# A change to a kernel

A Trainium2 kernel in raw Bass. Each change is traced through the code before it is run; then its result is given, and at the end why.

## The inputs

From the reference program:

~~~python
kernel_name = 'mk_cond_resid_d4_seqx_r4_8e9143'
~~~

The reference program's inputs, by name, type and shape:

~~~text
x: float32 [16, 256, 256]
itok_B_0_7: int32 [16]
condB_zX: float32 [16]
condB_zY: float32 [16]
condB_zR: float32 [16]
fside_BxSxS_0: float32 [16, 256, 256]
itok_B_18_1004: int32 [16]
itok_B_0_2: int32 [16]
L0_cond_weight: float32 [8, 256, 256]
L0_cond_bias: float32 [8, 256]
L2_cond_Wq: float32 [256, 256]
L2_cond_bq: float32 [256]
L2_cond_Wk: float32 [256, 256]
L2_cond_bk: float32 [256]
L2_cond_Wv: float32 [256, 256]
L2_cond_bv: float32 [256]
L2_cond_Wo: float32 [256, 256]
L2_cond_bo: float32 [256]
L2_cond_b_prev: float32 [1, 1, 256]
L2_cond_b_self: float32 [1, 1, 256]
L3_cond_wi: float32 [5, 256, 1024]
L3_cond_wo: float32 [5, 1024, 256]
L3_cond_swi: float32 [2, 256, 1024]
L3_cond_swo: float32 [2, 1024, 256]
L3_cond_g1: float32 [768, 256]
L3_cond_g2: float32 [256, 3]
~~~

## The kernel

This version passes the check below. Parts that the changes do not touch are left out, as marked.

~~~python
from contextlib import ExitStack
import numpy as np
import concourse.bass as bass
from concourse import mybir
ALU = mybir.AluOpType
ACT = mybir.ActivationFunctionType
F32 = mybir.dt.float32
F32R = mybir.dt.float32r
BF16 = mybir.dt.bfloat16
F16 = mybir.dt.float16
I32 = mybir.dt.int32
AX_X = mybir.AxisListType.X
P = 128
B = 16
S = 256
D = 256
C = D // P
H = 16
DH = D // H
SCALE = 1.0 / DH ** 0.5
HALF = H // 2
F = 1024
FC = F // P
NE = 3
CHOSEN = 2
STEPS = 4
LSTEPS = NE * STEPS
VW = 3 * DH + 1
ROWS_MAX = 3 * DH + 1
# ... lines 30 to 55 stand in the diff
        return
    eng.wait_ge(sem, value)
def build(nc, x, side, seq_len, subject, label, z, w0, b0, wqkvo, vecs, bv, wi, wo, swi, swo,
          g1, g2, consts, iota, out):
    with ExitStack() as ctx:
        def sb(name, shape, dt=F32):
            return ctx.enter_context(nc.sbuf_tensor(name, shape, dt))
        def bank(name):
            return ctx.enter_context(nc.psum_tensor(name, [P, 512], F32))
        def sem(name):
            return ctx.enter_context(nc.semaphore(name))
# ... lines 67 to 76 left out
        vec = sb("vec", [P, C, NVEC])
# ... lines 78 to 84 left out
        label_sb = sb("label_sb", [1, B], I32)
# ... lines 86 to 88 left out
        b0_sb = sb("b0_sb", [P, C])
        z_sb = sb("z_sb", [P, 3])
# ... lines 91 to 97 stand in the diff
        s_lo = sb("s_lo", [P, C, S], F32R)
        p_hi = sb("p_hi", [P, C, S], F32R)
        p_lo = sb("p_lo", [P, C, S], F32R)
# ... lines 101 to 108 stand in the diff
        x3_lo = sb("x3_lo", [P, C, S], F32R)
        q_rows = sb("q_rows", [P, HALF, S], F32R)
        k_rows = sb("k_rows", [P, HALF, S], F32R)
        v_self = sb("v_self", [P, C, D])
        v_cols = sb("v_cols", [P, C, H, VW], BF16)
        s_self = sb("s_self", [P, C, H])
        s_max = sb("s_max", [P, C, H])
# ... lines 116 to 128 stand in the diff
        mask_dram = nc.dram_tensor("mask_scratch", (B, S), F32R, kind="Internal").ap()
        front_bank = [bank("front0"), bank("front1")]
        pv_bank = [bank("pv0"), bank("pv1")]
# ... lines 132 to 138 left out
        rows_set = sem("rows_set")
# ... lines 140 to 145 left out
        filled = sem("filled")
        freed_act = sem("freed_act")
        freed_dve = sem("freed_dve")
        hi_done = sem("hi_done")
        x1_split = sem("x1_split")
        x2_split = sem("x2_split")
# ... lines 152 to 157 stand in the diff
        v_split = sem("v_split")
# ... lines 159 to 169 stand in the diff
        hid_filled = sem("hid_filled")
        hid_hi_done = sem("hid_hi_done")
# ... lines 172 to 177 left out
        logits_read = sem("logits_read")
        gate_exp = sem("gate_exp")
# ... lines 180 to 186 stand in the diff
            return t[:, :].rearrange("p (c t) -> p c t", c=C)
        def wait_filled(eng, i, name):
            wait(eng, filled, NU, i, USE[name] + 1)
        def wait_freed_dve(eng, i, name):
# ... lines 191 to 196 stand in the diff
            return w_in, w_out
        block = ctx.enter_context(nc.Block())
        @block.sync
        def _(sp):
            def load_x(b):
                sp.dma_start(x_nat[:, :, :], x[bass.ds(b, 1)].rearrange("o (n p) d -> p (o n) d", p=P)).then_inc(x_in, 16)
            def load_s(b):
                sp.dma_start(s_nat[:, :, :], side[bass.ds(b, 1)].rearrange("o (n p) d -> p (o n) d", p=P)).then_inc(s_in, 16)
            def chooser(row, b, count):
                return sp.value_load(row[0:1, bass.ds(b, 1)], min_val=0, max_val=count - 1)
# ... lines 207 to 211 left out
            def load_wi(kind):
                sp.dma_start(raw[:, :].rearrange("p (k f) -> p k f", k=C),
                             wi[bass.ds(kind, 1)].rearrange("o (k p) f -> p (o k) f", p=P)).then_inc(raw_in, 16)
            def load_wo(kind):
                sp.dma_start(raw[:, :].rearrange("p (f d) -> p f d", d=D),
                             wo[bass.ds(kind, 1)].rearrange("o (f p) d -> p (o f) d", p=P)).then_inc(raw_in, 16)
            def load_shared(n):
                if n % 2 == 0:
                    sp.dma_start(raw[:, :].rearrange("p (k f) -> p k f", k=C),
                                 swi[n // 2].rearrange("(k p) f -> p k f", p=P)).then_inc(raw_in, 16)
                else:
# ... lines 223 to 237 stand in the diff
                    load_w0(who)
                elif name == "sT":
                    wait_filled(sp, i, "sT")
                    load_s(nxt)
                    if first:
                        sp.wait_ge(w_split, 1)
# ... lines 244 to 261 stand in the diff
                    load_small(nxt, who)
                    wait_freed_dve(sp, i, "kp")
# ... lines 264 to 283 stand in the diff
                    load_wi(kind)
            def store(j):
                wait(sp, out_copied, C, j, C)
                sp.dma_start(out[bass.ds(j, 1)].rearrange("o (n p) d -> p (o n) d", p=P), out_nat[:, :, :]).then_inc(stored, 16)
            sp.dma_start(subject_sb[:, :], subject).then_inc(consts_in, 16)
            sp.dma_start(label_sb[:, :], label).then_inc(consts_in, 16)
# ... lines 290 to 299 left out
            sp.dma_start(e_out[:, 0, :, :].rearrange("p c t -> p (c t)"), consts[:, P:5 * P]).then_inc(consts_in, 16)
            sp.dma_start(head_ones[:, :], consts[:, 5 * P:5 * P + C * H]).then_inc(consts_in, 16)
            sp.dma_start(iota_sb[:, :], iota).then_inc(consts_in, 16)
            sp.dma_start(len_sb[:, :], seq_len).then_inc(consts_in, 16)
            sp.dma_start(bv_row[:, :], bv.to_broadcast([P, D])).then_inc(consts_in, 16)
# ... lines 305 to 307 left out
            sp.dma_start(mask_dram.bitcast(F32), mask_rows[:, :].bitcast(F32)).then_inc(stored, 16)
            sp.wait_ge(stored, 16)
# ... lines 310 to 315 stand in the diff
                for name in BOTH:
                    if name == "out1":
# ... lines 318 to 320 left out
            kind = chooser(label_sb, B - 1, wo.shape[0])
            wait(sp, w_split, 2, B - 1, 5)
            load_wo(kind)
            store(B - 1)
            sp.wait_ge(x_in, 16 * (B + 1))
# ... lines 326 to 330 left out
        def _(pe):
# ... lines 332 to 335 left out
            def linear(n):
                return (lin_hi[:, n, :].rearrange("p (k f) -> p k f", k=C),
                        lin_lo[:, n, :].rearrange("p (k f) -> p k f", k=C))
            def feature_major(psum, w, a_hi, a_lo):
                for c in range(C):
                    for k in range(C):
                        last = product(psum[:, c * S:(c + 1) * S], w[0][:, k, c * P:(c + 1) * P],
                                       w[1][:, k, c * P:(c + 1) * P], a_hi[:, k, :], a_lo[:, k, :], k == 0, k == C - 1)
                return last
# ... lines 345 to 350 left out
            def transposed(psum, src):
                for c in range(C):
                    for t in range(C):
                        last = nc.tensor.transpose(psum[:, c * S + t * P:c * S + (t + 1) * P],
                                                   src[:, t, c * P:(c + 1) * P], ident[:, :])
                return last
            def open_bank(i, name):
                u, turn = USE[name] - 2, i
                if u < 0:
                    u, turn = u + NU, i - 1
# ... lines 361 to 382 stand in the diff
                if name == "xT":
                    wait(pe, x_in, 16, i, 16)
# ... lines 385 to 399 left out
                elif name == "lap":
                    wait(pe, x1_split, 1, i, 1)
                    for c in range(C):
                        acc = psum[:, c * S:(c + 1) * S]
# ... lines 404 to 417 left out
                elif name == "kp":
                    wait(pe, x2_split, 1, i, 1)
                    last = feature_major(psum, linear(1), x_hi, x_lo)
                elif name == "vp":
                    last = token_major(psum, linear(2), x_hi, x_lo)
# ... lines 423 to 430 stand in the diff
                                                k_rows[at:at + ROWS_MAX, slot, :], start=True, stop=True)
                elif name == "mT":
                    wait(pe, max_done, 1, i, 1)
                    for t in range(C):
                        last = nc.tensor.transpose(psum[0:H, t * P:(t + 1) * P], s_max[:, t, :], ident[:, :])
# ... lines 436 to 455 stand in the diff
                if s == 0:
                    wait(pe, x3_split, 1, j, 1)
                    pe.wait_ge(w_split, 4)
                if s == CHOSEN * STEPS:
                    wait(pe, w_split, 2, j, 5)
                if s >= 2:
                    wait(pe, hid_split, LSTEPS, j, s - 1)
                psum = hid_bank[s % 2]
                for f in range(2):
                    at = (2 * (s % STEPS) + f) * P
# ... lines 466 to 469 left out
            def project(s, j):
                e = s // STEPS
                (_, hi), (_, lo) = expert_w(exp_hi, e), expert_w(exp_lo, e)
                wait(pe, hid_split, LSTEPS, j, s + 1)
                if s and s % STEPS == 0:
                    wait(pe, e_out_done, NE, j, e)
                if s == CHOSEN * STEPS:
                    wait(pe, w_split, 2, j, 6)
                for f in range(2):
                    n = 2 * (s % STEPS) + f
                    for c in range(C):
                        last = product(out_bank[c][:, 0:S], hi[:, n, c * P:(c + 1) * P], lo[:, n, c * P:(c + 1) * P],
# ... lines 482 to 489 stand in the diff
                        project(s - 1, j)
                elif name == "Lend":
                    project(LSTEPS - 1, j)
                elif name == "gate":
                    wait(pe, e_out_done, NE, j, NE)
                    for c in range(C):
                        for n in range(NE * C):
                            e = (CHOSEN, 0, 1)[n // C]
                            last = nc.tensor.matmul(out_bank[0][:, c:c + 1], gate1[:, n, c * P:(c + 1) * P],
                                                    e_out[:, e, n % C, 0:1], start=(n == 0), stop=(n == NE * C - 1))
                    last.then_inc(gate_done, 1)
                elif name == "logits":
                    wait(pe, gate_relu, 1, j, 1)
                    for c in range(C):
                        last = nc.tensor.matmul(out_bank[1][:, 0:3], gate_h[:, c, :], gate2[:, c, :],
                                                start=(c == 0), stop=(c == C - 1))
                    last.then_inc(logits_done, 1)
                elif name in ("out0", "out1"):
                    t = int(name[3])
                    if t == 0:
                        wait(pe, mixed, 1, j, 1)
                    wait(pe, hid_split, LSTEPS, j, LSTEPS - 1 + t)
                    for c in range(C):
                        last = nc.tensor.transpose(hid_bank[t][:, c * P:(c + 1) * P],
                                                   e_out[:, CHOSEN, c, t * P:(t + 1) * P], ident[:, :])
                    last.then_inc(hid_filled, 1)
            pe.wait_ge(lin_in, 64)
            pe.wait_ge(consts_in, 16 * 11)
            for c in range(C):
                for k in range(C):
                    at = k * D + c * P
                    nc.tensor.matmul(pv_bank[0][:, c:c + 1], raw[:, at:at + P], vec[:, k, B_SELF:B_SELF + 1],
                                     start=(k == 0), stop=(k == C - 1))
            for c in range(C):
                for k in range(C):
                    at = C * D + k * D + c * P
# ... lines 526 to 529 left out
            pe.wait_ge(lin_split, 1)
            for name in FRONT:
# ... lines 532 to 543 stand in the diff
                wait_filled(act, i, name)
                psum = chunked(front_psum(name))
                if bias is None:
                    last = nc.scalar.activation(dst[:, :, :], psum, ACT.Copy)
                else:
                    for c in range(C):
                        last = nc.scalar.activation(dst[:, c, :], psum[:, c, :], ACT.Identity, bias=bias[:, c:c + 1])
                last.then_inc(hi_done, 1)
            def front(name, i):
                if name == "xT":
                    wait_filled(act, i, name)
# ... lines 555 to 561 stand in the diff
                elif name == "ks":
                    wait_filled(act, i, name)
# ... lines 564 to 566 left out
                    last.then_inc(freed_act, 1)
# ... lines 568 to 574 stand in the diff
                    wait(act, pv_done, H, i - 1, H)
# ... lines 576 to 578 left out
                elif name == "mT":
                    wait(act, d_self_done, 1, i, 1)
                    nc.scalar.activation(p_self[:, :, :], d_self[:, :, :], ACT.Exp, scale=SCALE).then_inc(p_self_done, 1)
# ... lines 582 to 594 stand in the diff
            def keep_output(e, j):
                wait(act, step_done, LSTEPS, j, (e + 1) * STEPS)
# ... lines 597 to 604 stand in the diff
                        wait(act, step_done, LSTEPS, j, s - 1)
                    nc.scalar.activation(hid_hi[:, s % 2, :], hid_bank[s % 2][:, :], ACT.Relu).then_inc(hid_hi_done, 1)
                    if s and s % STEPS == 0:
                        keep_output(s // STEPS - 1, j)
                elif name == "Lend":
                    keep_output(NE - 1, j)
                elif name == "logits":
                    wait(act, logits_read, 1, j, 1)
                    nc.scalar.activation(gate_s[:, 4:7], gate_s[:, 1:4], ACT.Exp).then_inc(gate_exp, 1)
                elif name in ("out0", "out1"):
                    t = int(name[3])
                    wait(act, hid_filled, LSTEPS + C, j, LSTEPS + t + 1)
                    if t == 0:
                        wait(act, stored, 16, j, 16)
                    nc.scalar.activation(out_nat[:, t, :], hid_bank[t][:, 0:D], ACT.Copy).then_inc(out_copied, 1)
            act.wait_ge(consts_set, 4)
            act.wait_ge(rows_set, 3)
            for name in FRONT:
# ... lines 623 to 639 stand in the diff
        def _(dve):
            linked = {}
            def link(ins, sem_, per_turn, turn):
                linked[sem_] = linked.get(sem_, 0) + 1
                ins.then_inc(sem_, 1)
                wait(dve, sem_, per_turn, turn, linked[sem_])
            def lo_part(i, name, hi, lo, bias=None):
                wait(dve, hi_done, NHI, i, HI_OF[name])
                psum = chunked(front_psum(name))
                if bias is None:
                    return nc.vector.tensor_tensor(lo[:, :, :], psum, hi[:, :, :].bitcast(F32), ALU.subtract)
                for c in range(C):
                    last = nc.vector.scalar_tensor_tensor(lo[:, c, :], psum[:, c, :], bias[:, c:c + 1],
                                                          hi[:, c, :].bitcast(F32), ALU.add, ALU.subtract)
                return last
            def front(name, i):
                def linkf(ins):
                    link(ins, front_link, FRONT_LINKS, i)
                def split(src, hi, lo):
                    linkf(nc.vector.tensor_copy(hi[:, :, :], src[:, :, :]))
                    return nc.vector.tensor_tensor(lo[:, :, :], src[:, :, :], hi[:, :, :].bitcast(F32), ALU.subtract)
# ... lines 661 to 667 left out
                elif name == "x1":
# ... lines 669 to 673 left out
                    nc.vector.scalar_tensor_tensor(x1T[:, 1, :], psum[:, 1, :], b0_sb[:, 1:2], x1T[:, 1, :],
                                                   ALU.add, ALU.add).then_inc(freed_dve, 1)
                    wait_freed_dve(dve, i, name)
                    split(x1T, x_hi, x_lo).then_inc(x1_split, 1)
                    nc.vector.tensor_tensor(lapy[:, :, 1:S - 1], x1T[:, :, 0:S - 2], x1T[:, :, 2:S], ALU.add)
                    linkf(nc.vector.tensor_scalar(lapy[:, :, 0:S:S - 1], x1T[:, :, 1:S - 1:S - 3], 2.0, None, ALU.mult))
                    linkf(nc.vector.scalar_tensor_tensor(lapy[:, :, :], x1T[:, :, :], -2.0, lapy[:, :, :], ALU.mult, ALU.add))
                    linkf(nc.vector.tensor_scalar(react[:, :, :], x1T[:, :, :], z_neg[:, :], z_one[:, :], ALU.mult, ALU.add))
# ... lines 682 to 687 stand in the diff
                    for c in range(C):
# ... lines 689 to 700 stand in the diff
                        last = nc.vector.tensor_tensor(v_self[:, t, :], psum[:, t, :], bv_row[:, :], ALU.add)
                    last.then_inc(freed_dve, 1)
                elif name == "self":
                    wait_filled(dve, i, name)
                    nc.vector.tensor_copy(s_self[:, :, :], front_psum(name)[:, 0:C * H].rearrange("p (t h) -> p t h", h=H)
                                          ).then_inc(freed_dve, 1)
                elif name == "kp":
                    lo_part(i, name, p_hi, p_lo, ebias[:, 2, :]).then_inc(freed_dve, 1)
# ... lines 709 to 713 left out
                elif name[0] == "S":
                    h = int(name[1:])
                    wait_filled(dve, i, name)
                    nc.vector.tensor_reduce(s_max[:, :, h:h + 1], psum, AX_X, ALU.max).then_inc(freed_dve, 1)
# ... lines 718 to 723 left out
                elif name == "mT":
                    wait_filled(dve, i, name)
                    rows = front_psum(name)[0:H, 0:S]
# ... lines 727 to 734 stand in the diff
                    for t in range(C):
                        sums = pv_bank[t][:, 0:HALF * VW].rearrange("p (h w) -> p h w", w=VW)
                        nc.vector.tensor_reduce(att[:, t, HALF * DH * half:HALF * DH * (half + 1)].rearrange("p (h d) -> p h d", d=DH),
# ... lines 738 to 743 stand in the diff
                        sums = att[:, :, :].rearrange("p t (h d) -> p (t h) d", d=DH)
                        flat = [P, C * H, DH]
                        linkf(nc.vector.tensor_tensor(own, own, p_self[:, :, :].rearrange("p t h -> p (t h)").unsqueeze(2).to_broadcast(flat),
                                                      ALU.mult))
                        nc.vector.reciprocal(den[:, :, :], den[:, :, :])
# ... lines 749 to 768 stand in the diff
                                                   hid_hi[:, s % 2, :].bitcast(F32), ALU.max, ALU.subtract).then_inc(hid_split, 1)
                elif name == "gate":
                    wait(dve, gate_done, 1, j, 1)
                    nc.vector.tensor_scalar(gate_h[:, :, :], out_bank[0][:, 0:C].unsqueeze(2).to_broadcast([P, C, P]), 0.0, None,
                                            ALU.max).then_inc(gate_relu, 1)
                elif name == "logits":
                    wait(dve, logits_done, 1, j, 1)
                    linke(nc.vector.tensor_reduce(gate_s[:, 0:1], out_bank[1][:, 0:3], AX_X, ALU.max))
                    nc.vector.tensor_scalar(gate_s[:, 1:4], out_bank[1][:, 0:3], gate_s[:, 0:1], None, ALU.subtract
                                            ).then_inc(logits_read, 1)
                elif name == "mix":
                    wait(dve, gate_exp, 1, j, 1)
                    linke(nc.vector.tensor_reduce(gate_s[:, 7:8], gate_s[:, 4:7], AX_X, ALU.add))
                    linke(nc.vector.reciprocal(gate_s[:, 8:9], gate_s[:, 7:8]))
                    linke(nc.vector.tensor_scalar(gate_s[:, 9:12], gate_s[:, 4:7], gate_s[:, 8:9], None, ALU.mult))
                    y = e_out[:, CHOSEN, :, :]
# ... lines 785 to 799 stand in the diff
            nc.vector.tensor_tensor(lin_lo[:, :, :].rearrange("p n f -> p (n f)"), raw[:, :],
                                    lin_hi[:, :, :].rearrange("p n f -> p (n f)").bitcast(F32), ALU.subtract).then_inc(lin_split, 1)
            dve.wait_ge(consts_in, 16 * 11)
            nc.vector.tensor_copy(lap_mats[:, :], e_out[:, 0, :, :].rearrange("p c t -> p (c t)")).then_inc(consts_set, 1)
            nc.vector.tensor_copy(len_f[:, :], len_sb[:, :]).then_inc(consts_set, 1)
            dve.wait_ge(consts_set, 3)
            nc.vector.tensor_scalar(mask_rows[:, :], iota_sb[:, :], len_f[:, :], MASKED, ALU.is_ge, ALU.mult).then_inc(mask_set, 1)
# ... lines 807 to 809 left out
            nc.vector.tensor_tensor(ebias[:, 2, :], pv_bank[0][:, 2:6:2], vec[:, :, BK], ALU.add).then_inc(consts_set, 1)
            dve.wait_ge(consts_set, 4)
# ... lines 812 to 818 stand in the diff
                pool.wait_ge(raw_in, 16 * (n + 1))
# ... lines 820 to 822 left out
                nc.gpsimd.tensor_tensor(exp_lo[:, n // 2, cols], raw[:, :], exp_hi[:, n // 2, cols].bitcast(F32),
                                        ALU.subtract).then_inc(w_split, 1)
            def split_chosen(n, j):
                wait(pool, chosen_hi, 2, j, n + 1)
                cols = slice(n * C * F, (n + 1) * C * F)
# ... lines 828 to 838 stand in the diff
                    for t in range(C):
                        v = v_prev[:, t, :].rearrange("p (h d) -> p h d", d=DH)
                        rest = v_rest[:, t, :].rearrange("p (h d) -> p h d", d=DH)
                        part = [v_cols[:, t, :, n * DH:(n + 1) * DH] for n in range(3)]
                        nc.gpsimd.tensor_tensor(part[1], v, part[0], ALU.subtract)
                        nc.gpsimd.tensor_tensor(rest, v, part[0], ALU.subtract).then_inc(v_link, 1)
# ... lines 845 to 849 left out
                elif name == "S8" and first:
# ... lines 851 to 859 stand in the diff
            pool.wait_ge(rows_set, 3)
            for name in FRONT:
# ... lines 862 to 866 left out
            split_chosen(1, B - 1)
def kernel(**inputs):
# ... lines 869 to 875 stand in the diff
                      a["L2_cond_Wo"][v_perm, :]])
# ... lines 877 to 880 left out
    lap = np.zeros((D, D), np.float32)
    for m in range(D):
        lap[m, m] = -2.0
        for k in (m - 1, m + 1):
            lap[k if 0 <= k < D else 2 * m - k, m] += 1.0
# ... lines 886 to 892 stand in the diff
    arrays = {
        "x": a["x"], "side": a["fside_BxSxS_0"], "seq_len": a["itok_B_18_1004"].reshape(B, 1),
# ... lines 895 to 907 left out
~~~

## The check

Each version is built for the chip and then run in the instruction-level simulator with its race detector on. The run must end, and the outputs must be finite and agree with the reference within bounds. A version can fail by a data race, a semaphore race, a deadlock, NaN or inf, wrong values, a read of memory that it has not written, or a refusal by the build. The simulator fills memory that was never written with NaN and refuses most reads of bytes that still belong to an earlier tile.

## Change 1, to the kernel above

~~~diff
--- before.py
+++ after.py
@@ -30,26 +30,29 @@
 ROWS_EXP = ROWS_MAX + 2
 MASKED = -1.0e30
 USES = (["xT", "wT", "sT", "x1", "ks", "q", "lap", "vs", "self", "kp", "vp"]
-        + [f"S{h}" for h in range(H)] + ["mT"] + [f"E{h}" for h in range(H)] + ["aT", "wo"])
+        + [f"S{h}" for h in range(H)] + ["mT"] + [f"E{h}" for h in range(H)])
 USE = {name: n for n, name in enumerate(USES)}
 NU = len(USES)
 assert NU % 2 == 0
 ACT_FREES = {"ks"} | {f"E{h}" for h in range(H)}
 N_ACT = [sum(x in ACT_FREES for x in USES[:u + 1]) for u in range(NU)]
 N_DVE = [u + 1 - N_ACT[u] for u in range(NU)]
-HI_OF = {name: n + 1 for n, name in enumerate(["xT", "wT", "sT", "q", "kp", "aT"])}
+HI_OF = {name: n + 1 for n, name in enumerate(["xT", "wT", "sT", "q", "kp"])}
 NHI = len(HI_OF)
-FRONT = (["xT", "wT", "sT", "x1", "ks", "q", "lap", "vs", "self", "kp", "vp"]
-         + [f"S{h}" for h in range(H)] + ["mT"] + [f"E{h}" for h in range(H)] + ["pvend", "aT", "wo"])
-EXPERTS = [f"L{s}" for s in range(LSTEPS)] + ["Lend", "gate", "logits", "mix", "out0", "out1"]
-AFTER = {"sT": ["L0"], "q": ["L1"], "vs": ["L2"], "self": ["L3"], "vp": ["L4"], "S5": ["L5"],
-         "S10": ["L6"], "S15": ["L7"], "mT": ["L8", "L9"], "E1": ["L10"], "E3": ["L11"],
-         "E5": ["Lend"], "E7": ["gate"], "E10": ["logits"], "E12": ["mix"], "E15": ["out0", "out1"]}
+FRONT = USES + ["pvend"]
+REST = ["aT", "wo"] + [f"L{s}" for s in range(LSTEPS)] + ["Lend", "gate", "logits", "mix", "out0", "out1"]
+AFTER = {"sT": ["aT"], "lap": ["wo"], "vp": ["L0", "L1"], "S3": ["L2"], "S7": ["L3"], "S11": ["L4"], "S15": ["L5"],
+         "mT": ["L6", "L7"], "E1": ["L8"], "E3": ["L9"], "E5": ["L10"], "E7": ["L11"], "E9": ["Lend"],
+         "E10": ["gate"], "E12": ["logits"], "E13": ["mix"], "pvend": ["out0", "out1"]}
 BOTH = [x for stage in FRONT for x in [stage] + AFTER.get(stage, [])]
-assert [x for x in BOTH if x in EXPERTS] == EXPERTS
+assert [x for x in BOTH if x in REST] == REST
+NPROB = 3
+DVE_LO = [h for h in range(H) if h % 2]
+N_LO_DVE = [sum(g in DVE_LO for g in range(h + 1)) for h in range(H)]
+N_LO_POOL = [h + 1 - N_LO_DVE[h] for h in range(H)]
 BQ, BK, BO, B_PREV, B_SELF, NVEC = range(6)
-FRONT_LINKS = 11
-EXPERT_LINKS = 6
+FRONT_LINKS = 10
+REST_LINKS = 8
 def wait(eng, sem, per_turn, turn, n):
     value = turn * per_turn + n
     if isinstance(value, int) and value <= 0:
@@ -91,7 +94,9 @@
         z_neg = sb("z_neg", [P, 1])
         z_one = sb("z_one", [P, 1])
         x1T = sb("x1T", [P, C, S])
-        att = x1T
+        att = sb("att", [P, C, D])
+        att_hi = sb("att_hi", [P, C, S], F32R)
+        att_lo = sb("att_lo", [P, C, S], F32R)
         x_hi = sb("x_hi", [P, C, S], F32R)
         x_lo = sb("x_lo", [P, C, S], F32R)
         s_hi = sb("s_hi", [P, C, S], F32R)
@@ -101,8 +106,7 @@
         ksT = sb("ksT", [P, C, S])
         lapy = sb("lapy", [P, C, S])
         v_prev = lapy
-        react = sb("react", [P, C, S])
-        v_rest = react
+        v_rest = x1T
         x2T = sb("x2T", [P, C, S])
         x3T = sb("x3T", [P, C, S])
         x3_hi = sb("x3_hi", [P, C, S], F32R)
@@ -116,13 +120,14 @@
         d_self = sb("d_self", [P, C, H])
         p_self = sb("p_self", [P, C, H])
         max_rows = sb("max_rows", [H, 2, S], F32R)
-        prob = sb("prob", [P, 2, 2 * S])
-        prob_hi = sb("prob_hi", [P, 2, 2 * S], F16)
-        prob_lo = sb("prob_lo", [P, 2, 2 * S], F16)
+        prob = sb("prob", [P, NPROB, 2 * S])
+        prob_hi = sb("prob_hi", [P, NPROB, 2 * S], F16)
+        prob_lo = sb("prob_lo", [P, NPROB, 2 * S], F16)
         den = sb("den", [P, C, H])
         hid_hi = sb("hid_hi", [P, 2, 2 * S], F32R)
         hid_lo = sb("hid_lo", [P, 2, 2 * S], F32R)
         e_out = sb("e_out", [P, NE, C, S])
+        react = e_out[:, 0, :, :]
         gate_h = sb("gate_h", [P, C, P])
         gate_s = sb("gate_s", [P, 12])
         out_nat = sb("out_nat", [P, C, D])
@@ -152,6 +157,7 @@
         x3_split = sem("x3_split")
         q_placed = sem("q_placed")
         k_placed = sem("k_placed")
+        mask_placed = sem("mask_placed")
         max_placed = sem("max_placed")
         v_hi = sem("v_hi")
         v_link = sem("v_link")
@@ -159,11 +165,16 @@
         max_done = sem("max_done")
         d_self_done = sem("d_self_done")
         p_self_done = sem("p_self_done")
-        prob_split = sem("prob_split")
+        prob_split_dve = sem("prob_split_dve")
+        prob_split_pool = sem("prob_split_pool")
         pv_done = sem("pv_done")
         pv_freed = sem("pv_freed")
         att_done = sem("att_done")
         front_link = sem("front_link")
+        att_turned = sem("att_turned")
+        att_hi_done = sem("att_hi_done")
+        att_split = sem("att_split")
+        wo_done = sem("wo_done")
         w_hi_done = sem("w_hi_done")
         w_split = sem("w_split")
         chosen_hi = sem("chosen_hi")
@@ -180,7 +191,7 @@
         mixed = sem("mixed")
         out_copied = sem("out_copied")
         stored = sem("stored")
-        expert_link = sem("expert_link")
+        rest_link = sem("rest_link")
         def front_psum(name):
             return front_bank[USE[name] % 2]
         def chunked(t):
@@ -191,6 +202,11 @@
             wait(eng, freed_dve, N_DVE[-1], i, N_DVE[USE[name]])
         def wait_freed_act(eng, i, name):
             wait(eng, freed_act, N_ACT[-1], i, N_ACT[USE[name]])
+        def wait_prob_split(eng, i, h):
+            if h in DVE_LO:
+                wait(eng, prob_split_dve, N_LO_DVE[-1], i, N_LO_DVE[h])
+            elif h >= 0:
+                wait(eng, prob_split_pool, N_LO_POOL[-1], i, N_LO_POOL[h])
         def expert_w(part, e):
             w_in = part[:, e, 0:C * F].rearrange("p (k f) -> p k f", k=C)
             w_out = part[:, e, C * F:2 * C * F].rearrange("p (f d) -> p f d", d=D)
@@ -223,15 +239,19 @@
                     sp.dma_start(raw[:, :].rearrange("p (f d) -> p f d", d=D),
                                  swo[n // 2].rearrange("(f p) d -> p f d", p=P)).then_inc(raw_in, 16)
             def place(rows, part, first_row, done):
-                for c in range(C):
-                    for e in range(2):
-                        sp.dma_start(rows[64 * e + first_row:64 * e + first_row + DH, 4 * c:4 * c + 4, :].bitcast(F32),
-                                     part[64 * e:64 * e + 64, c, :].bitcast(F32)).then_inc(done, 16)
+                for e in range(2):
+                    sp.dma_start(rows[64 * e + first_row:64 * e + first_row + DH, :, :].bitcast(F32),
+                                 part[64 * e:64 * e + 64, :, :].bitcast(F32)).then_inc(done, 16)
             def stage(name, i, first):
                 nxt = (i + 1) % B
+                if name in REST:
+                    return
                 if name == "xT":
                     wait_filled(sp, i, "xT")
                     load_x(nxt)
+                    sp.dma_start(k_rows[3 * DH:64 + 3 * DH + 1:64, :, :].bitcast(F32),
+                                 mask_dram[bass.ds(i, 1), :].bitcast(F32).unsqueeze(1).to_broadcast([2, HALF, S])
+                                 ).then_inc(mask_placed, 16)
                 elif name == "wT":
                     who = chooser(subject_sb, nxt, w0.shape[0])
                     wait_filled(sp, i, "wT")
@@ -244,18 +264,12 @@
                         load_shared(1)
                 elif name == "q":
                     wait_freed_dve(sp, i, "q")
-                    if first:
-                        sp.wait_ge(rows_set, 2)
                     place(q_rows, p_hi, 0, q_placed)
                     place(q_rows, p_lo, DH, q_placed)
                     place(q_rows, p_hi, 2 * DH, q_placed)
                     if first:
                         sp.wait_ge(w_split, 2)
                         load_shared(2)
-                    else:
-                        kind = chooser(label_sb, i - 1, wo.shape[0])
-                        wait(sp, w_split, 2, i - 1, 5)
-                        load_wo(kind)
                 elif name == "kp":
                     who = chooser(subject_sb, nxt, w0.shape[0])
                     wait(sp, x2_split, 1, i, 1)
@@ -264,20 +278,19 @@
                     place(k_rows, p_hi, 0, k_placed)
                     place(k_rows, p_hi, DH, k_placed)
                     place(k_rows, p_lo, 2 * DH, k_placed)
-                    for e in range(2):
-                        sp.dma_start(k_rows[64 * e + 3 * DH:64 * e + 3 * DH + 1, :, :].bitcast(F32),
-                                     mask_dram[bass.ds(i, 1), :].bitcast(F32).unsqueeze(1).to_broadcast([1, HALF, S])
-                                     ).then_inc(k_placed, 16)
                 elif name == "vp" and first:
                     sp.wait_ge(w_split, 3)
                     load_shared(3)
+                elif name == "S1" and not first:
+                    kind = chooser(label_sb, i - 1, wo.shape[0])
+                    wait(sp, w_split, 2, i - 1, 5)
+                    load_wo(kind)
                 elif name == "mT":
                     wait_freed_dve(sp, i, "mT")
-                    for e in range(2):
-                        for j in range(2):
-                            row = 64 * e + ROWS_MAX + j
-                            sp.dma_start(q_rows[row:row + 1, :, :].bitcast(F32),
-                                         max_rows[HALF * e:HALF * e + HALF, j, :].bitcast(F32)).then_inc(max_placed, 16)
+                    for j in range(2):
+                        row = ROWS_MAX + j
+                        sp.dma_start(q_rows[row:64 + row + 1:64, :, :].bitcast(F32),
+                                     max_rows[:, j, :].bitcast(F32)).then_inc(max_placed, 16)
                 elif name == "E2":
                     kind = chooser(label_sb, i, wi.shape[0])
                     wait(sp, w_split, 2, i, 4)
@@ -310,6 +323,7 @@
             sp.wait_ge(lin_split, 1)
             sp.wait_ge(bias_done, 1)
             load_shared(0)
+            sp.wait_ge(rows_set, 2)
             for name in FRONT:
                 stage(name, 0, True)
             with sp.Fori(1, B) as i:
@@ -361,22 +375,22 @@
                 (wait_freed_act if USES[u] in ACT_FREES else wait_freed_dve)(pe, turn, USES[u])
                 return front_bank[USE[name] % 2]
             def attend(i, h):
-                wait(pe, prob_split, H, i, h + 1)
+                wait_prob_split(pe, i, h)
                 if h == 0:
                     wait(pe, v_split, 1, i, 1)
-                    wait(pe, pv_freed, 2, i - 1, 2)
                 if h == HALF:
                     wait(pe, pv_freed, 2, i, 1)
                 for t in range(C):
                     acc = pv_bank[t][:, (h % HALF) * VW:(h % HALF + 1) * VW]
                     for k in range(C):
                         at = k * S + t * P
-                        nc.tensor.matmul(acc, prob_hi[:, h % 2, at:at + P], v_cols[:, k, h, :], start=(k == 0), stop=False)
-                        last = nc.tensor.matmul(acc, prob_lo[:, h % 2, at:at + P], v_cols[:, k, h, :],
+                        nc.tensor.matmul(acc, prob_hi[:, h % NPROB, at:at + P], v_cols[:, k, h, :], start=(k == 0), stop=False)
+                        last = nc.tensor.matmul(acc, prob_lo[:, h % NPROB, at:at + P], v_cols[:, k, h, :],
                                                 start=False, stop=(k == C - 1))
                 last.then_inc(pv_done, 1)
             def front(name, i):
                 if name == "pvend":
+                    attend(i, H - 2)
                     attend(i, H - 1)
                     return
                 psum = open_bank(i, name)
@@ -423,8 +437,9 @@
                 elif name[0] == "S":
                     h = int(name[1:])
                     if h == 0:
-                        wait(pe, q_placed, 16 * 12, i, 16 * 12)
-                        wait(pe, k_placed, 16 * 14, i, 16 * 14)
+                        wait(pe, q_placed, 16 * 6, i, 16 * 6)
+                        wait(pe, k_placed, 16 * 6, i, 16 * 6)
+                        wait(pe, mask_placed, 16, i, 16)
                     at, slot = 64 * (h // HALF), h % HALF
                     for t in range(C):
                         last = nc.tensor.matmul(psum[:, t * S:(t + 1) * S], q_rows[at:at + ROWS_MAX, slot, t * P:(t + 1) * P],
@@ -436,20 +451,14 @@
                 elif name[0] == "E":
                     h = int(name[1:])
                     if h == 0:
-                        wait(pe, max_placed, 16 * 4, i, 16 * 4)
+                        wait(pe, max_placed, 16 * 2, i, 16 * 2)
                     at, slot = 64 * (h // HALF), h % HALF
                     for k in range(C):
                         last = nc.tensor.matmul(psum[:, k * S:(k + 1) * S], k_rows[at:at + ROWS_EXP, slot, k * P:(k + 1) * P],
                                                 q_rows[at:at + ROWS_EXP, slot, :], start=True, stop=True)
-                elif name == "aT":
-                    wait(pe, att_done, 1, i, 1)
-                    last = transposed(psum, att)
-                elif name == "wo":
-                    wait_freed_dve(pe, i, "aT")
-                    last = feature_major(psum, linear(3), s_hi, s_lo)
                 last.then_inc(filled, 1)
-                if name[0] == "E" and name != "E0":
-                    attend(i, int(name[1:]) - 1)
+                if name[0] == "E" and int(name[1:]) >= 2:
+                    attend(i, int(name[1:]) - 2)
             def hidden(s, j):
                 e = s // STEPS
                 (hi, _), (lo, _) = expert_w(exp_hi, e), expert_w(exp_lo, e)
@@ -482,8 +491,14 @@
                                        hid_hi[:, s % 2, f * S:(f + 1) * S], hid_lo[:, s % 2, f * S:(f + 1) * S],
                                        n == 0, n == FC - 1)
                 last.then_inc(step_done, 1)
-            def experts(name, j):
-                if name[1:].isdigit() and name[0] == "L":
+            def rest(name, j):
+                if name == "aT":
+                    wait(pe, att_done, 1, j, 1)
+                    transposed(pv_bank[0], att).then_inc(att_turned, 1)
+                elif name == "wo":
+                    wait(pe, att_split, 1, j, 1)
+                    feature_major(pv_bank[1], linear(3), att_hi, att_lo).then_inc(wo_done, 1)
+                elif name[1:].isdigit() and name[0] == "L":
                     s = int(name[1:])
                     hidden(s, j)
                     if s:
@@ -532,12 +547,12 @@
                 front(name, 0)
             with pe.Fori(1, B) as i:
                 for name in BOTH:
-                    if name in EXPERTS:
-                        experts(name, i - 1)
+                    if name in REST:
+                        rest(name, i - 1)
                     else:
                         front(name, i)
-            for name in EXPERTS:
-                experts(name, B - 1)
+            for name in REST:
+                rest(name, B - 1)
         @block.scalar
         def _(act):
             def round_hi(i, name, dst, bias=None):
@@ -555,7 +570,7 @@
                     nc.scalar.activation(x1T[:, :, :], chunked(front_psum(name)), ACT.Copy)
                     round_hi(i, name, x_hi)
                 elif name == "wT":
-                    wait(act, k_placed, 16 * 14, i - 1, 16 * 14)
+                    wait(act, k_placed, 16 * 6, i - 1, 16 * 6)
                     round_hi(i, name, p_hi)
                 elif name == "sT":
                     round_hi(i, name, s_hi)
@@ -568,7 +583,7 @@
                 elif name == "q":
                     round_hi(i, name, p_hi, ebias[:, 0, :])
                 elif name == "kp":
-                    wait(act, q_placed, 16 * 12, i, 16 * 12)
+                    wait(act, q_placed, 16 * 6, i, 16 * 6)
                     round_hi(i, name, p_hi, ebias[:, 2, :])
                 elif name == "vp":
                     wait_freed_dve(act, i, "vp")
@@ -582,13 +597,13 @@
                 elif name[0] == "E":
                     h = int(name[1:])
                     wait_filled(act, i, name)
-                    wait(act, prob_split, H, i, h - 1)
+                    if h >= NPROB:
+                        wait_prob_split(act, i, h - NPROB)
                     psum = front_psum(name)
-                    nc.scalar.activation(prob[:, h % 2, :], psum[:, :], ACT.Exp, scale=SCALE)
-                    wait(act, pv_done, H, i, h - 1)
-                    nc.scalar.activation(prob_hi[:, h % 2, :], psum[:, :], ACT.Exp, scale=SCALE).then_inc(freed_act, 1)
-                elif name == "aT":
-                    round_hi(i, name, s_hi)
+                    nc.scalar.activation(prob[:, h % NPROB, :], psum[:, :], ACT.Exp, scale=SCALE)
+                    if h >= NPROB:
+                        wait(act, pv_done, H, i, h - NPROB + 1)
+                    nc.scalar.activation(prob_hi[:, h % NPROB, :], psum[:, :], ACT.Exp, scale=SCALE).then_inc(freed_act, 1)
             def chosen_hi_part(n, j):
                 wait(act, raw_in, 32, j, 16 * (4 + n + 1))
                 nc.scalar.activation(exp_hi[:, CHOSEN, n * C * F:(n + 1) * C * F], raw[:, :], ACT.Copy).then_inc(chosen_hi, 1)
@@ -597,8 +612,11 @@
                 for c in range(C):
                     last = nc.scalar.activation(e_out[:, e, c, :], out_bank[c][:, 0:S], ACT.Copy)
                 last.then_inc(e_out_done, 1)
-            def experts(name, j):
-                if name[1:].isdigit() and name[0] == "L":
+            def rest(name, j):
+                if name == "aT":
+                    wait(act, att_turned, 1, j, 1)
+                    nc.scalar.activation(att_hi[:, :, :], chunked(pv_bank[0]), ACT.Copy).then_inc(att_hi_done, 1)
+                elif name[1:].isdigit() and name[0] == "L":
                     s = int(name[1:])
                     wait(act, hid_filled, LSTEPS + C, j, s + 1)
                     if s >= 2:
@@ -623,17 +641,17 @@
                 front(name, 0)
             with act.Fori(1, B) as i:
                 for name in BOTH:
-                    if name in EXPERTS:
-                        experts(name, i - 1)
+                    if name in REST:
+                        rest(name, i - 1)
                     else:
                         front(name, i)
-                    if name == "xT":
+                    if name == "vp":
                         chosen_hi_part(0, i - 1)
-                    elif name == "vs":
+                    elif name == "S12":
                         chosen_hi_part(1, i - 1)
             chosen_hi_part(0, B - 1)
-            for name in EXPERTS:
-                experts(name, B - 1)
+            for name in REST:
+                rest(name, B - 1)
                 if name == "L4":
                     chosen_hi_part(1, B - 1)
         @block.vector
@@ -682,6 +700,12 @@
                     linkf(nc.vector.tensor_tensor(react[:, :, :], react[:, :, :], x1T[:, :, :], ALU.mult))
                     linkf(nc.vector.scalar_tensor_tensor(react[:, :, :], lapy[:, :, :], z_sb[:, 1:2], react[:, :, :],
                                                          ALU.mult, ALU.add))
+                elif name == "lap":
+                    wait_filled(dve, i, name)
+                    nc.vector.scalar_tensor_tensor(x2T[:, :, :], psum, z_sb[:, 0:1], react[:, :, :],
+                                                   ALU.mult, ALU.add).then_inc(freed_dve, 1)
+                    wait_freed_dve(dve, i, name)
+                    split(x2T, x_hi, x_lo).then_inc(x2_split, 1)
                 elif name == "q":
                     lo_part(i, name, p_hi, p_lo, ebias[:, 0, :])
                     wait_freed_act(dve, i, "ks")
@@ -689,12 +713,6 @@
                         last = nc.vector.scalar_tensor_tensor(ksT[:, c, :], psum[:, c, :], ebias[:, 0, c:c + 1],
                                                               ksT[:, c, :], ALU.add, ALU.mult)
                     last.then_inc(freed_dve, 1)
-                elif name == "lap":
-                    wait_filled(dve, i, name)
-                    nc.vector.scalar_tensor_tensor(x2T[:, :, :], psum, z_sb[:, 0:1], react[:, :, :],
-                                                   ALU.mult, ALU.add).then_inc(freed_dve, 1)
-                    wait_freed_dve(dve, i, name)
-                    split(x2T, x_hi, x_lo).then_inc(x2_split, 1)
                 elif name == "vs":
                     wait_filled(dve, i, name)
                     for t in range(C):
@@ -727,8 +745,13 @@
                     linkf(nc.vector.tensor_scalar(max_rows[:, 0, :], rows, -1.0, None, ALU.mult))
                     nc.vector.scalar_tensor_tensor(max_rows[:, 1, :], rows, -1.0, max_rows[:, 0, :].bitcast(F32),
                                                    ALU.mult, ALU.subtract).then_inc(freed_dve, 1)
-                elif name in ("E8", "pvend"):
-                    half = 0 if name == "E8" else 1
+                if name[0] == "E" and int(name[1:]) in DVE_LO:
+                    h = int(name[1:])
+                    wait_freed_act(dve, i, name)
+                    nc.vector.tensor_tensor(prob_lo[:, h % NPROB, :], prob[:, h % NPROB, :], prob_hi[:, h % NPROB, :],
+                                            ALU.subtract).then_inc(prob_split_dve, 1)
+                if name in ("E9", "pvend"):
+                    half = 0 if name == "E9" else 1
                     wait(dve, pv_done, H, i, HALF * (half + 1))
                     wait(dve, p_self_done, 1, i, 1)
                     heads = slice(HALF * half, HALF * (half + 1))
@@ -738,6 +761,9 @@
                                                 sums[:, :, 0:3 * DH].rearrange("p h (g d) -> p h d g", g=3), AX_X, ALU.add)
                         last = nc.vector.tensor_tensor(den[:, t, heads], sums[:, :, 3 * DH], p_self[:, t, heads], ALU.add)
                     last.then_inc(pv_freed, 1)
+                    if half == 1:
+                        for c in range(C):
+                            nc.vector.tensor_scalar(x3T[:, c, :], x2T[:, c, :], vec[:, c, BO:BO + 1], None, ALU.add)
                     if half == 1:
                         wait(dve, pv_freed, 2, i, 2)
                         own = v_self[:, :, :].rearrange("p t (h d) -> p (t h) d", d=DH)
@@ -749,20 +775,19 @@
                         linkf(nc.vector.tensor_tensor(sums, sums, own, ALU.add))
                         nc.vector.tensor_tensor(sums, sums, den[:, :, :].rearrange("p t h -> p (t h)").unsqueeze(2).to_broadcast(flat),
                                                 ALU.mult).then_inc(att_done, 1)
-                elif name == "aT":
-                    lo_part(i, name, s_hi, s_lo).then_inc(freed_dve, 1)
+            def rest(name, j):
+                def linke(ins):
+                    link(ins, rest_link, REST_LINKS, j)
+                if name == "aT":
+                    wait(dve, att_hi_done, 1, j, 1)
+                    nc.vector.tensor_tensor(att_lo[:, :, :], chunked(pv_bank[0]), att_hi[:, :, :].bitcast(F32),
+                                            ALU.subtract).then_inc(att_split, 1)
                 elif name == "wo":
-                    wait_filled(dve, i, name)
-                    for c in range(C):
-                        last = nc.vector.scalar_tensor_tensor(x3T[:, c, :], psum[:, c, :], vec[:, c, BO:BO + 1], x2T[:, c, :],
-                                                              ALU.add, ALU.add)
-                    last.then_inc(freed_dve, 1)
-                    wait_freed_dve(dve, i, name)
-                    split(x3T, x3_hi, x3_lo).then_inc(x3_split, 1)
-            def experts(name, j):
-                def linke(ins):
-                    link(ins, expert_link, EXPERT_LINKS, j)
-                if name[1:].isdigit() and name[0] == "L":
+                    wait(dve, wo_done, 1, j, 1)
+                    linke(nc.vector.tensor_tensor(x3T[:, :, :], chunked(pv_bank[1]), x3T[:, :, :], ALU.add))
+                    linke(nc.vector.tensor_copy(x3_hi[:, :, :], x3T[:, :, :]))
+                    nc.vector.tensor_tensor(x3_lo[:, :, :], x3T[:, :, :], x3_hi[:, :, :].bitcast(F32), ALU.subtract).then_inc(x3_split, 1)
+                elif name[1:].isdigit() and name[0] == "L":
                     s = int(name[1:])
                     wait(dve, hid_hi_done, LSTEPS, j, s + 1)
                     nc.vector.scalar_tensor_tensor(hid_lo[:, s % 2, :], hid_bank[s % 2][:, :], 0.0,
@@ -785,15 +810,17 @@
                     linke(nc.vector.scalar_tensor_tensor(y, y, gate_s[:, 9:10], x3T[:, :, :], ALU.mult, ALU.add))
                     linke(nc.vector.scalar_tensor_tensor(y, e_out[:, 0, :, :], gate_s[:, 10:11], y, ALU.mult, ALU.add))
                     nc.vector.scalar_tensor_tensor(y, e_out[:, 1, :, :], gate_s[:, 11:12], y, ALU.mult, ALU.add).then_inc(mixed, 1)
+            def own_order(names):
+                return [x for name in names if name != "q" for x in ([name, "q"] if name == "lap" else [name])]
             def turn(names, i, j):
                 linked.clear()
-                for name in names:
-                    if name in EXPERTS:
-                        experts(name, j)
+                for name in own_order(names):
+                    if name in REST:
+                        rest(name, j)
                     else:
                         front(name, i)
                 assert linked.get(front_link, FRONT_LINKS) == FRONT_LINKS, linked
-                assert linked.get(expert_link, EXPERT_LINKS) == EXPERT_LINKS, linked
+                assert linked.get(rest_link, REST_LINKS) == REST_LINKS, linked
             dve.wait_ge(lin_in, 64)
             nc.vector.tensor_copy(lin_hi[:, :, :].rearrange("p n f -> p (n f)"), raw[:, :]).then_inc(consts_set, 1)
             dve.wait_ge(consts_set, 1)
@@ -812,7 +839,7 @@
             turn(FRONT, 0, None)
             with dve.Fori(1, B) as i:
                 turn(BOTH, i, i - 1)
-            turn(EXPERTS, None, B - 1)
+            turn(REST, None, B - 1)
         @block.gpsimd
         def _(pool):
             def split_shared(n):
@@ -828,11 +855,13 @@
                 nc.gpsimd.tensor_tensor(exp_lo[:, CHOSEN, cols], raw[:, :], exp_hi[:, CHOSEN, cols].bitcast(F32),
                                         ALU.subtract).then_inc(w_split, 1)
             def front(name, i, first):
+                if name[0] == "S" and name != "S8" and name != "S12":
+                    return
                 if first and name in ("xT", "sT"):
                     split_shared(("xT", "sT").index(name))
-                elif name == "xT":
+                elif name == "kp" and not first:
                     split_chosen(0, i - 1)
-                elif name == "q" and not first:
+                elif name == "S12" and not first:
                     split_chosen(1, i - 1)
                 elif name == "vp":
                     wait(pool, v_hi, 1, i, 1)
@@ -851,9 +880,10 @@
                     split_shared(3)
                 elif name[0] == "E":
                     h = int(name[1:])
-                    wait_freed_act(pool, i, name)
-                    nc.gpsimd.tensor_tensor(prob_lo[:, h % 2, :], prob[:, h % 2, :], prob_hi[:, h % 2, :],
-                                            ALU.subtract).then_inc(prob_split, 1)
+                    if h not in DVE_LO:
+                        wait_freed_act(pool, i, name)
+                        nc.gpsimd.tensor_tensor(prob_lo[:, h % NPROB, :], prob[:, h % NPROB, :], prob_hi[:, h % NPROB, :],
+                                                ALU.subtract).then_inc(prob_split_pool, 1)
             nc.gpsimd.memset(q_rows[:, :, :].bitcast(F32), 1.0).then_inc(rows_set, 1)
             nc.gpsimd.memset(k_rows[:, :, :].bitcast(F32), 1.0).then_inc(rows_set, 1)
             nc.gpsimd.memset(v_cols[:, :, :, :], 1.0).then_inc(rows_set, 1)
@@ -869,7 +899,7 @@
     import concourse.bacc as bacc
     from concourse.bass_utils import run_bass_kernel_spmd as run
     a = {k: np.ascontiguousarray(v) for k, v in inputs.items()}
-    order = [8 * c + 4 * e + n for e in range(2) for c in range(2) for n in range(4)]
+    order = [8 * c + 4 * e + n for e in range(2) for n in range(4) for c in range(2)]
     v_perm = np.array([h * DH + d for h in order for d in range(DH)])
     qk_perm = np.array([P * c + 64 * e + DH * n + d for c in range(2) for e in range(2) for d in range(DH) for n in range(4)])
     wqkvo = np.stack([a["L2_cond_Wq"][:, qk_perm], a["L2_cond_Wk"][:, qk_perm], a["L2_cond_Wv"][:, v_perm],
@@ -886,7 +916,7 @@
     ones = np.zeros((P, C, H), np.float32)
     for c in range(C):
         for m in range(P):
-            ones[m, c, (m // 64) * HALF + 4 * c + m % 4] = 1.0
+            ones[m, c, (m // 64) * HALF + 2 * (m % 4) + c] = 1.0
     consts = np.concatenate([np.eye(P, dtype=np.float32), lap[0:P, 0:P], lap[P:, P:], lap[P:, 0:P], lap[0:P, P:],
                              ones.reshape(P, C * H)], axis=1)
     iota = np.tile(np.arange(S, dtype=np.float32), (B, 1))
~~~

### Trace

1. Hunks in order.
- Schedule constants: `aT` and `wo` leave `USES` and `HI_OF` and join `REST`. `AFTER` is new, `NPROB = 3`, and `DVE_LO` takes odd heads. `FRONT_LINKS` becomes 10 and `REST_LINKS` 8.
- Buffers: `att`, `att_hi`, `att_lo` are new; `v_rest = x1T`; `react = e_out[:, 0, :, :]`; `prob*` have three slots.
- Semaphores: `mask_placed`, two `prob_split_*`, `att_turned`, `att_hi_done`, `att_split`, `wo_done`, `rest_link`.
- Sync engine: `place` uses two DMAs instead of four, the mask load moves to `xT`, `load_wo` moves to `S1`, max rows take two DMAs.
- PE: `attend` lags two heads, `aT`/`wo` go to `pv_bank`, one `pv_freed` wait is removed.
- ACT: prob slots, `att_hi`, `chosen_hi_part` moved.
- DVE: odd `prob_lo`, `x3T` pre-add, `rest`, and a reordering `own_order`.
- Pool: even `prob_lo`, `split_chosen` moved.
- Host: `order` and `ones` permuted.

2. Parity and counts. `USES` has 11 + 16 + 1 + 16 = 44 names, even. For `xT` in turn 0 the bank's previous user is `E14` with turn -1; that value is not positive, so the wait vanishes. In turn 1 it is `E14` of turn 0, freed by ACT. The bank rotation itself closes.

3. `place`: does the new DMA put heads where `order` says? Source order is (d, n, c, S), since `qk_perm` puts d*4+n on a partition. The destination is 16 rows by 8 slots, so slot = 2n + c. `order` now runs e, n, c, and `ones` uses `HALF + 2 * (m % 4) + c` for the upper half. They agree. Three places per tensor at two DMAs each give `16 * 6`. The max-row DMA moves 16 rows of `max_rows` into two rows of 8 slots, and two of them give `16 * 2`.

4. The mask row: can the early DMA overwrite a row still read? It follows `wait_filled(sp, i, "xT")`, and PE reaches `xT` after `E15` of the previous turn. The Trainium skill says matmuls complete in program order, so the old `k_rows` reads are done. For turn 0, `sp.wait_ge(rows_set, 2)` orders the memsets. Closed.

5. `react` in `e_out[:, 0]`. DVE writes it at `x1` and reads it at `lap`; ACT overwrites it in `keep_output(0, j)` at `L4`. That waits `step_done`, which rests on `x3_split`, issued by DVE in `wo` after `lap`. The prior turn's PE `gate` read is covered by DVE's `gate_done` wait. The initial constants are copied by DVE before `x1`. Closed.

6. `v_rest = x1T`. Pool writes it at `vp` after `v_hi`, which ACT gives only after `wait_freed_dve(act, i, "vp")`, past the DVE reads in `x1`. ACT rewrites `x1T` at the next `xT`, after `E15`, which waits `pv_done`; PE's first `attend` waits `v_split`. Closed.

7. `pv_bank`. PE `aT` waits `att_done`, after DVE's reads. `wo` waits `att_split`, so both readers of bank 0 are through. Bank 1 is read by DVE before `x3_split`, which PE awaits at `L0`, ahead of `attend(i, 0)` at `E2`. The removed wait is replaced. Closed.

8. Prob slots. At `E3` ACT waits for the split of head 0 and `pv_done` of 1; at `E15`, the split of head 12 and 13. PE has issued attends 0 to 12 by the end of `E14`, so the second wait can be met. Odd splits are eight on DVE and even ones eight on Pool; the running counts match their own engine's order. Closed.

9. DVE order. `own_order` drops `q` where it stands and yields `[name, "q"]` for `lap`. For `FRONT` the DVE order is `xT, wT, sT, x1, ks, lap, q, vs, ...`. `USES` still says `ks, q, lap`. Do the waits counted by `N_DVE` survive this?

`N_DVE[u] = u + 1 - N_ACT[u]`, with only `ks` freed by ACT so far: `xT` 1, `wT` 2, `sT` 3, `x1` 4, `ks` 4, `q` 5, `lap` 6. `wait_freed_dve` is `wait(eng, freed_dve, N_DVE[-1], i, N_DVE[USE[name]])`.

10. Run turn 0 on DVE. After `x1`, `freed_dve` is 4; the `x1` code's own `wait_freed_dve(dve, i, name)` expects exactly 4, which confirms the count. Next is `lap`: `wait_filled` for 7. PE can get there: `q` uses bank 1 once `x1` frees it, and `lap` uses bank 0 once ACT frees `ks`. The `x2T` instruction then does `.then_inc(freed_dve, 1)`, reaching 5. The next line is `wait_freed_dve(dve, i, name)` with name `lap`, so it needs 6.

The missing increment is `q`'s `last.then_inc(freed_dve, 1)`, which stands after this wait in DVE's own stream. Could another engine supply it? Each unit of `freed_dve` belongs to a use that DVE frees, and the later ones (`vs`, `self`, `kp`) are also after the wait on DVE. ACT increments `freed_act`. So DVE waits at 5 for 6 for ever, in turn 0, on every schedule.

11. Consequences of the early 5. `wait_freed_dve(sp, i, "q")` also needs 5 and passes on `lap`'s increment, so SP begins placing `p_hi` and `p_lo` before DVE has run `q`. No printed wait orders that read after ACT's `round_hi(i, "q", p_hi, ...)`, since SP never awaits `hi_done`. Likewise PE `vs`, in `q`'s bank, passes its free wait at 5, unordered with ACT's read of `q`. These are unordered accesses as well, though ACT's `q` work probably ends earlier in time: PE fills `lap` only after `x1_split`. Whether a detector stops on them before the stall is not settled by the printed text.

12. The stall spreads: `x2_split` follows the stuck wait, PE `kp` needs `x2_split`, and SP `kp` needs it as well. Nothing later can revive DVE.

13. Weighing. The buffer aliases, head permutation and prob ring hold. The fault is the reordering of `lap` before `q` with cumulative counts still in `USES` order. The self-wait on DVE is certain in the first turn. The unordered `q` placement is the rival report, since it happens at about the same point. The forecast is a hang with DVE at `freed_dve` 5 of 6.

Verdict before the run: it deadlocks (chance of passing: 3 in 100).

### Result

The version failed with a data race.

~~~text
RaceCondition: Single-core race (core 0)
READ(p_hi) without proper synchronization with prior op WRITE(p_hi) which is Activation instruction #7, but this READ is only synchronized with Activation instructions through #6. The current op is SDMA packets on HWDGE queue of SP (qSPDynamicHW) engines 0,1,2,3,4,5,6,7,8,9,10,11,12,13,14,15 (#27 on engine 0).
Prior Instruction I-2005 : ACT Activation wait:S[filled]>=6 out=[dt.float32r@p_hi_set:[[512, 128], [1, 256]]] in=[dt.float32@front1_set:[[512, 128], [1, 256]], dt.float32@ebias_set:[[6, 128], [1, 1]], 1, 0] func=ActivationFunctionType.Identity 
Current Instruction I-129 :  SP DMACopy wait:S[freed_dve]>=5 out=[dt.float32@q_rows_set:[[2048, 16], [512, 4], [1, 512]]] in=[dt.float32@p_hi_set:[[512, 64], [1, 1], [1, 512]]] queue=qSPDynamicHW mode=Copy oob_is_err=True cce_op=AluOpType.bypass single_packet=False ant_dge_precooked=False  update:S[q_placed]+=16
~~~

## Trying a fix

Step 11 of the trace found this race, rooted in step 9's order: the `freed_dve>=5` of DMA I-129 is met by `lap`, so nothing orders its read of `p_hi` after ACT I-2005. The counts of `q` and `lap` must follow `own_order`; swapping them also mends step 10's stall.

~~~diff
--- before.py
+++ after.py
@@ -38,4 +38,5 @@
 N_ACT = [sum(x in ACT_FREES for x in USES[:u + 1]) for u in range(NU)]
 N_DVE = [u + 1 - N_ACT[u] for u in range(NU)]
+N_DVE[USE["q"]], N_DVE[USE["lap"]] = N_DVE[USE["lap"]], N_DVE[USE["q"]]
 HI_OF = {name: n + 1 for n, name in enumerate(["xT", "wT", "sT", "q", "kp"])}
 NHI = len(HI_OF)
~~~

`lap` now waits for 5 and `q` for 6, so DVE passes its own wait, and SP and PE `vs` wait until DVE has run `q` behind `hi_done`. PE `self` asks only 5 for its bank, but follows `vs`, which asked 6. PE fills `lap` without DVE's `q`, so no cycle arises. The early `x2_split` leaves later users ordered. The risk is a second fault in later stages or left-out lines, hidden until now. Chance of passing: 82 in 100.

The patched version passed the check.

The pass confirms that exchanging the counts of `q` and `lap` ends the reported race, and the run also got past DVE's wait inside `lap`; the patched version was not run on a chip. The patch cures the fault and gives up no part of the change: DVE still runs `lap` first. Letting `own_order` return its names unchanged would be another place, at the price of that order. The second pair, PE `vs`, was not tested alone.

## Why change 1 failed

A cumulative wait protects what the counted increment followed, not the use whose name the wait carries. The message's report rests on that: here SP's read of `p_hi` needs a semaphore path from ACT's write. Before the change the path ran through DVE's `q`: its `lo_part` waited on `hi_done`, and only then did `q` increment.

A chip would be harmed: DVE would wait for an increment that stands later in its own stream. Whether `p_hi` would be read stale there was not run.

The trace in hindsight. Step 10's arithmetic is right: DVE stops at 5 waiting for 6. Step 11 found the reported pair but left its rank open, and step 13 chose the hang. The assumption was that the certain stall would be reported before the unordered access. Yet SP's wait passes on the very increment that leaves DVE stuck, and the stated check runs with a race detector on; a hang shows only when nothing more can move. That ACT's work "probably ends earlier in time" does not help, since the detector asks for an ordering path.

Step 11's second pair, PE `vs` against ACT's read of `q`'s bank, rests on the same count; in the patched version `q` is 6, reached after DVE's `hi_done` wait, so that pair is ordered too. Step 1 has a slip that decides nothing: only `aT` leaves `HI_OF`, since `wo` never stood there.

To carry over. When one engine's order of work is changed, rebuild each cumulative semaphore count whose increments moved from that engine's own order. If a too-early increment releases an access that nothing else orders after a conflicting one, while the engine that gave it then stalls on the same semaphore, forecast the race before the hang under a race detector.
